# A change to a kernel

A Trainium2 kernel in raw Bass. Each change is traced through the code before it is run; then its result is given, and at the end why.

## The inputs

From the reference program:

~~~python
kernel_name = 'mk_recurrent_d2_jaxref_r8_d492d1'
~~~

The reference program's inputs, by name, type and shape:

~~~text
L0_attn_x: float32 [16, 256, 128]
L0_attn_A: float32 [64, 64]
L0_attn_Bw: float32 [64, 128]
L0_attn_Bb: float32 [64]
L0_attn_Cw: float32 [128, 64]
L0_attn_Cb: float32 [128]
L0_attn_Dw: float32 [128, 128]
L0_attn_Db: float32 [128]
L0_attn_W_ih: float32 [384, 128]
L0_attn_b_ih: float32 [384]
L0_attn_W_hh: float32 [384, 128]
L0_attn_b_hh: float32 [384]
L0_attn_proj_w: float32 [128, 128]
L0_attn_proj_b: float32 [128]
L0_attn_gate_w: float32 [2, 128]
L0_attn_gate_b: float32 [2]
L0_ffn_Wr: float32 [128, 8]
L0_ffn_W1: float32 [8, 128, 512]
L0_ffn_b1: float32 [8, 512]
L0_ffn_W2: float32 [8, 512, 128]
L0_ffn_b2: float32 [8, 128]
L1_attn_wq: float32 [1024, 128]
L1_attn_bq: float32 [1024]
L1_attn_wk: float32 [1024, 128]
L1_attn_bk: float32 [1024]
L1_attn_wv: float32 [1024, 128]
L1_attn_bv: float32 [1024]
L1_attn_wo: float32 [128, 1024]
L1_attn_bo: float32 [128]
L1_ffn_router_w: float32 [160, 128]
L1_ffn_expert_bias: float32 [160]
L1_ffn_w_gate: float32 [160, 64, 128]
L1_ffn_w_down: float32 [160, 128, 64]
L1_ffn_w_gate_shared: float32 [64, 128]
L1_ffn_w_down_shared: float32 [128, 64]
~~~

## The kernel

This version passes the check below. Parts that the changes do not touch are left out, as marked.

~~~python
from contextlib import ExitStack
import numpy as np
import concourse.bass as bass
from concourse import mybir
ALU = mybir.AluOpType
ACT = mybir.ActivationFunctionType
F32 = mybir.dt.float32
BF16 = mybir.dt.bfloat16
I32 = mybir.dt.int32
F32R = mybir.dt.float32r
U8 = mybir.dt.uint8
AX_X = mybir.AxisListType.X
P = 128
B, T = 16, 256
NTOK = B * T
NT = NTOK // P
NG = NTOK // 512
E0, F0 = 8, 512
# ... lines 19 to 24 stand in the diff
STEPS_ROUTING = 16
STEPS_RESIDENT = 0
EPS = 1e-5
HEADS, HD = 16, 64
PAIRS = HEADS // 2
E1, TOPK1, F1 = 160, 8, 64
SLOT_TILES = -(-(NTOK * TOPK1 // P + E1 // 2) // 8) * 8
# ... lines 32 to 36 left out
        self.sem, self.n = sem, 0
# ... lines 38 to 41 left out
def build(nc, x, gin_w, half_w, misc_w, cols, rows, b2, w1, b1, w2,
          attn_w, attn_cols, attn_rows, router, router_row, w_gate, w_down, shared_gate, shared_down,
          jcols, sel_w, iotas, out):
    with ExitStack() as ctx:
        def sb(name, shape, dt=F32):
            return ctx.enter_context(nc.sbuf_tensor(name, shape, dt))
        def bank(name):
            return ctx.enter_context(nc.psum_tensor(name, [P, 512], F32))
# ... lines 50 to 56 stand in the diff
        ln_sq = sb("ln_sq", [P, NT])
        ln_std = sb("ln_std", [P, NT])
        ln_rstd = sb("ln_rstd", [P, NT])
        eps_col = sb("eps_col", [P, 1])
        misc = sb("misc", [P, 612])
        ident, upper, ones = misc[:, 0:128], misc[:, 128:256], misc[:, 256:384]
        dwT, desc, rgT = misc[:, 384:512], misc[:, 512:520], misc[:, 520:530]
        slot_base = misc[:, 530:546]
        spare = misc[:, 546:610]
# ... lines 66 to 68 left out
        def sb(name, shape, dt=F32, stack=layer0):
            return stack.enter_context(nc.sbuf_tensor(name, shape, dt))
# ... lines 71 to 75 left out
        gin_bias = sb("gin_bias", [P, 4])
        gin = sb("gin", [P, 4, B, T])
# ... lines 78 to 94 stand in the diff
        th_zv = sb("th_zv", [P, 2, 16])
        cand = sb("cand", [P, 16])
# ... lines 97 to 105 left out
        x_all = x_tok[:, :, :].rearrange("p n d -> p (n d)")
        scr = second[:, :, :].rearrange("p n d -> p (n d)")
        scr2 = hist_s[:, :, :].rearrange("p b t -> p (b t)")
        layer0.close()
        def sb(name, shape, dt=F32):
            return ctx.enter_context(nc.sbuf_tensor(name, shape, dt))
# ... lines 112 to 116 left out
        w_high1 = under("w_high1", NTOK, [P, 2 * HEADS * HD], F32R)
# ... lines 118 to 123 left out
        w_high0 = under("w_high0", NTOK // 2, [P, 2 * HEADS * HD], F32R)
        att = sb("att", [P, NT, P])
        att_flat = att[:, :, :].rearrange("p n d -> p (n d)")
        w_qk_high = [w_high0[:, :], w_high1[:, :]]
        hsT = gate1[:, 0:NTOK]
# ... lines 129 to 135 stand in the diff
        place8 = sb("place8", [P, NT, TOPK1])
        slot = sb("slot", [P, NT, TOPK1], I32)
        w8 = sb("w8", [P, NT, TOPK1])
        top8 = sb("top8", [P, NT, TOPK1])
        pair_row = sb("pair_row", [1, 4 * P], U8)
# ... lines 141 to 149 stand in the diff
        rT = small[:, 0:E1]
        cnt_f, cnt_inc, cnt_even, first_odd = (small[:, E1 + E1 // 2 * k:E1 + E1 // 2 * (k + 1)] for k in range(4))
        sel_f = small[:, E1:E1 + 63]
        cnt_i = small[:, 3 * E1:3 * E1 + E1 // 2].bitcast(I32)
# ... lines 154 to 162 left out
        def sb(name, shape, dt=F32, stack=attn_stack):
            return stack.enter_context(nc.sbuf_tensor(name, shape, dt))
        xb = sb("xb", [P, 2 * P])
        xr = sb("xr", [P, 2, T], F32R)
        qT = sb("qT", [P, 2, 2, T], F32R)
        kT = sb("kT", [P, 2, 2, T], F32R)
# ... lines 169 to 177 stand in the diff
        attn_stack.close()
        def sb(name, shape, dt=F32):
            return ctx.enter_context(nc.sbuf_tensor(name, shape, dt))
        slots_x = xn_tok[:, 0:16, :].rearrange("p (u h s) d -> p u h (s d)", u=2, h=2)
# ... lines 182 to 189 left out
        ps_t = [bank("ps_t0"), bank("ps_t1")]
        ps_r, ps_n, ps_zv, ps_rows = ps_rec[0], ps_rec[1], ps_t[0], ps_t[1]
        ps_qk, ps_v, ps_s, ps_ctx, ps_o = ps_rec[0], ps_rec[1], ps_up, ps_t[0], ps_t[1]
# ... lines 193 to 213 left out
        zeroed0 = sem("zeroed0")
# ... lines 215 to 217 left out
        scattered0 = [sem("scattered0_even"), sem("scattered0_odd")]
        gathered0 = [sem("rows0_gathered_even"), sem("rows0_gathered_odd")]
        rnn_ready = sem("rnn_ready")
# ... lines 221 to 228 left out
        x0_in = sem("x0_in")
        x0_turned = sem("x0_turned")
# ... lines 231 to 236 stand in the diff
        dve_step = sem("dve_step")
        silu_th = sem("silu_th")
# ... lines 239 to 300 left out
             "down1_done", "y_out", "y_stored"))
        recip_done = sem("recip_done")
# ... lines 303 to 310 stand in the diff
        @block.sync
        def _(sp):
            xd = x.rearrange("(n p) d -> p n d", p=P)
            for c in range(4):
                sp.dma_start(x_tok[:, 8 * c:8 * c + 8, :], xd[:, 8 * c:8 * c + 8, :]).then_inc(x_loaded[c], 16)
            sp.wait_ge(cleared, 1)
            for c in range(4):
                sp.wait_ge(x_loaded[c], 16)
            sp.wait_ge(consts_loaded, 16 * 7)
# ... lines 320 to 328 stand in the diff
                    .then_inc(x0_in, 16)
# ... lines 330 to 342 stand in the diff
                sp.dma_start(dst, src).then_inc(consts_loaded, 16)
            sp.wait_ge(y_ready, NG)
            sp.wait_ge(zeroed, 16 * (SLOTS // 1024))
            for dst, src in ((aw[:, :, :], attn_w.rearrange("p (k n) -> p k n", k=4)),
                             (acols[:, :, :], attn_cols.rearrange("p (k n) -> p k n", k=2)),
                             (sg_w[:, :], shared_gate), (sd_w[:, :], shared_down),
                             (arows[:, :], attn_rows.partition_broadcast(P))):
                sp.dma_start(dst, src).then_inc(attn_loaded, 16)
            sp.wait_ge(x1_ready, NG)
# ... lines 352 to 355 left out
            sp.dma_start(par_dram.rearrange("(p c) -> p c", p=P), tile_edge[:, :]).then_inc(table_stored, 16)
# ... lines 357 to 366 left out
            def load_slots(it, h, u):
                sp.dma_start(slots_x[:, u, h, :].rearrange("p (s d) -> p s d", d=P),
                             xs_dram[bass.ds(it * 1024 + h * 512, 512), :].rearrange("(s p) d -> p s d", p=P)) \
                    .then_inc(x_in[h][u], 16)
            def store_rows(it, h):
                sp.wait_ge(y_out[h], it + 2)
                sp.dma_start(ys_dram[bass.ds(it * 1024 + h * 512, 512), :].rearrange("(s p) d -> p s d", p=P),
# ... lines 374 to 386 left out
            for h in range(2):
                sp.sem_inc(y_stored[h], 16)
# ... lines 389 to 397 left out
            for g in range(NG):
                sp.wait_ge(y1_done, g + 2)
                sp.dma_start(outd[:, 4 * g:4 * g + 4, :], x_tok[:, 4 * g:4 * g + 4, :]).then_inc(stored, 16)
            sp.wait_ge(stored, 16 * NG)
# ... lines 402 to 407 left out
        def _(pool):
            nc.gpsimd.memset(zeros[:, :], 0.0).then_inc(cleared, 1)
            def load_expert(e):
                pool.dma_start(w1_sb[:, e % 2, :], w1[e]).then_inc(w1_loaded[e % 2], 16)
                pool.dma_start(w2_sb[:, e % 2, :, :], w2[e].rearrange("(c p) d -> p c d", p=P)) \
                    .then_inc(w2_loaded[e % 2], 16)
            load_expert(0)
            load_expert(1)
            pool.wait_ge(xn_ready, 4)
            pool.wait_ge(cleared, 1)
# ... lines 418 to 424 stand in the diff
                    pool.wait_ge(rnn_ready, STEPS_ROUTING + n * 6 // 5 - 2)
                for k in range(2):
# ... lines 427 to 447 stand in the diff
                pool.wait_ge(y_used, g + 1)
# ... lines 449 to 453 left out
            nc.gpsimd.tensor_tensor(w_low[:, :], w_qk, w_qk_high[0].bitcast(F32), ALU.subtract).then_inc(w_split, 1)
            pool.wait_ge(zeroed, 16 * (SLOTS // 1024))
            for n in range(NT):
                pool.wait_ge(slots_ready, n // 8 + 1)
                for k in range(TOPK1):
# ... lines 459 to 462 left out
                    nc.gpsimd.indirect_dma_start(xs_dram, bass.IndirectOffsetOnAxis(ap=slot[:, n, k:k + 1], axis=0),
                                                 xn_tok[:, n, :], None).then_inc(scattered[k % 2], 16)
            for h in range(2):
                pool.wait_ge(y_stored[h], 16 * (NBODY + 1))
            for i in range(NT * TOPK1):
                if i >= 16:
                    pool.wait_ge(acc1_used, i - 15)
                    if i % 2 == 0:
                        pool.wait_ge(tr_done, 2 * HB * PAIRS + (i - 16) // 2)
                if i >= 3:
                    pool.wait_ge(gathered[(i - 3) % 16], 16 * ((i - 3) // 16 + 1))
                nc.gpsimd.indirect_dma_start(rows_g[:, i % 16, :], None, ys_dram,
                                             bass.IndirectOffsetOnAxis(
                                                 ap=slot[:, i // TOPK1, i % TOPK1:i % TOPK1 + 1], axis=0)) \
                    .then_inc(gathered[i % 16], 16)
        @block.scalar
        def _(act):
# ... lines 480 to 484 left out
            act.dma_start(b2_sb[:, :], b2.partition_broadcast(P)).then_inc(consts_loaded, 16)
# ... lines 486 to 493 stand in the diff
                nc.scalar.activation(ln_std[:, :], ln_sq[:, :], ACT.Sqrt, bias=eps_col[:, :], scale=1.0 / P) \
# ... lines 495 to 499 left out
            def gin_out(g):
                act.wait_ge(turned, g + 1)
                nc.scalar.copy(xnT[:, 512 * g:512 * g + 512], ps_t[g % 2][:, :]).then_inc(xnT_ready, 1)
# ... lines 503 to 509 left out
            for c in range(4):
                square(0, scr2, c)
                if c == 0:
                    nc.scalar.activation(ln_rstd[:, NT - 1:NT], eps_col[:, :], ACT.Sqrt)
# ... lines 514 to 517 left out
            for g in (NG - 2, NG - 1):
# ... lines 519 to 530 left out
            def rows_out(g):
                act.wait_ge(x0_turned, g + 1)
                nc.scalar.copy(slots0_xT[:, :], ps_rows[:, 0:256]).then_inc(x0T_ready, 1)
            def unit(e, g):
                for j, chunks in enumerate(((0,), (1, 2), (3,), ())):
                    step(STEPS_BEFORE + g * 4 + j)
                    for c in chunks:
                        act.wait_ge(up_ready, g * 4 + c + 1)
                        if c >= 2:
                            act.wait_ge(down_done, g * 4 + c - 1)
                        nc.scalar.activation(h_sb[:, c % 2, :], ps_up[c % 2][:, 0:256], ACT.Gelu,
                                             bias=b1_sb[:, bass.ds(e * 4 + c, 1)]).then_inc(gelu_ready, 1)
                rows_out(g + 1)
            act.wait_ge(consts_loaded, 16 * 7)
            nc.scalar.activation(h_sb[:, 0, 0:16], ident[:, 0:16], ACT.Gelu)
            with act.Fori(0, STEPS_BEFORE // 4) as u:
# ... lines 547 to 549 left out
            with act.Fori(0, E0) as e:
                with act.Fori(0, UNITS0) as i:
                    unit(e, e * UNITS0 + i)
            with act.Fori((STEPS_BEFORE + STEPS_MOE) // 4, T // 4) as u:
                for j in range(4):
                    step(u * 4 + j)
            for g in range(NG):
# ... lines 557 to 561 left out
                if g < 4:
                    act.wait_ge(acc_final, 8 * g + 8)
                    nc.scalar.activation(sil[:, 1024 * g:1024 * g + 1024],
                                         xn_tok[:, 8 * g:8 * g + 8, :].rearrange("p n d -> p (n d)"), ACT.Tanh,
# ... lines 566 to 573 left out
            for g in range(NG):
                act.wait_ge(turned, NG + g + 1)
                nc.scalar.copy(xnT[:, 512 * g:512 * g + 512], ps_t[g % 2][:, :]).then_inc(xnT_ready, 1)
# ... lines 577 to 580 left out
            nc.scalar.mul(acols[:, 0, :], acols[:, 0, :], HD ** -0.5).then_inc(wq_scaled, 1)
# ... lines 582 to 586 left out
            def copy_inputs(b, x):
                nc.scalar.activation(xb[:, :], xnT[:, bass.ds((b % B) * T, T)], ACT.Identity).then_inc(xb_ready, 1)
            def inputs_high(b, x):
                nc.scalar.activation(xr[:, 0, :], xnT[:, bass.ds((b % B) * T, T)], ACT.Identity).then_inc(xr_high, 1)
            def qk_out(p, j, x, waits):
# ... lines 592 to 594 left out
                nc.scalar.activation(qT[:, j % 2, 0, :], ps_qk[:, 0:T], ACT.Identity, bias=acols[:, 0, j:j + 1])
                nc.scalar.activation(kT[:, j % 2, 0, :], ps_qk[:, T:2 * T], ACT.Identity, bias=acols[:, 1, j:j + 1]) \
# ... lines 597 to 603 left out
            def gate_y1(m):
                act.wait_ge(acc1_used, m * 32)
                act.wait_ge(y1_done, m)
                nc.scalar.activation(th_y.rearrange("p (n d) -> p n d", d=P), xn_tok[:, bass.ds(m * 4 - 4, 4), :],
# ... lines 608 to 613 left out
            def exps(p, j, a, waits):
# ... lines 615 to 617 left out
                for i in range(2):
                    nc.scalar.activation(probs[:, a, i, :], ps_s[a][:, T * i:T * i + T], ACT.Exp,
                                         bias=negmax[:, a, i:i + 1],
                                         accum_out=sums[:, j % 4, i, a:a + 1]).then_inc(exp_done, 1)
            def attend(b, x, first):
                for j in range(PAIRS):
                    p = b * PAIRS + j
                    early = first and j == 0
                    qk_out(p + 1, (j + 1) % PAIRS, x, not early)
                    if j == PAIRS - 2:
                        inputs_high(b + 1, x)
                    if j == PAIRS - 1:
# ... lines 630 to 641 left out
            def attend_half(b0, x):
# ... lines 643 to 646 left out
                if x:
                    act.wait_ge(q_mm, b0 * PAIRS + 1 + 2 * x)
# ... lines 649 to 651 left out
                qk_out(b0 * PAIRS, 0, x, False)
# ... lines 653 to 655 left out
                rsums_out((b0 + HB) * PAIRS - 1, True)
                probs_out((b0 + HB) * PAIRS - 1, 1, True)
# ... lines 658 to 661 left out
            act.sem_inc(y_out[0], 1)
# ... lines 663 to 665 left out
            def rows0_out(it):
                act.wait_ge(down1_done[0], it + 1)
                act.wait_ge(y_stored[0], 16 * (it + 1))
                nc.scalar.copy(slots_y[:, 0, :], ps_t[0][:, :]).then_inc(y_out[0], 1)
# ... lines 670 to 681 left out
            for g in range(NG):
# ... lines 683 to 686 left out
            gate_y1(NG)
        @block.tensor
        def _(pe):
            pe.wait_ge(consts_loaded, 16 * 7)
            def turn(g, layer=0):
                pe.wait_ge(xn_ready, 4 * layer + g // 2 + 1)
# ... lines 693 to 699 stand in the diff
                if g + 1 < NG:
                    turn(g + 1)
                pe.wait_ge(xnT_ready, g + 1)
                for k, dst in enumerate((ps_up[0][:, :], ps_up[1][:, :], ps_y[:, 0, :], ps_y[:, 1, :])):
                    if g:
                        pe.wait_ge(gin_act if k < 2 else gin_dve, 2 * (g - 1) + k % 2 + 1)
                    nc.tensor.matmul(dst, ginw[:, 128 * k:128 * k + 128], xnT[:, 512 * g:512 * g + 512],
# ... lines 707 to 711 left out
            last.then_inc(logits_ready, 1)
            def rank_sums(k):
# ... lines 714 to 720 stand in the diff
            def input_r(t):
                nc.tensor.matmul(ps_r[:, 0:16], ident, gin[:, 0, :, t], start=True, stop=False, skip_group_check=True)
            def input_zv(t):
                nc.tensor.matmul(ps_zv[:, 0:32], ident, gin[:, 1:3, :, t], start=True, stop=False,
                                 skip_group_check=True)
            def step(t, early=None, late=None):
                pe.wait_ge(rnn_ready, t + 1)
# ... lines 728 to 746 left out
            def turn_rows(g):
                pe.wait_ge(x0_in, 16 * (g + 1))
# ... lines 749 to 755 stand in the diff
                    pe.wait_ge(x0T_ready, g + 1)
                    pe.wait_ge(w1_loaded[wbuf], 16 * (ep + 1))
# ... lines 758 to 761 left out
            def down(g, ep, wbuf, j):
                pe.wait_ge(gelu_ready, g * 4 + j + 1)
                if j == 0:
                    pe.wait_ge(w2_loaded[wbuf], 16 * (ep + 1))
                    pe.wait_ge(y0_out, g + 1)
# ... lines 767 to 770 left out
                last.then_inc(down_done, 1)
            def unit(g, ep, wbuf):
# ... lines 773 to 775 left out
                t = STEPS_BEFORE + g * 4
# ... lines 777 to 781 left out
            pe.wait_ge(gin_act, 2 * NG)
            pe.wait_ge(gin_dve, 2 * NG)
            pe.wait_ge(rnn_ready, 1)
# ... lines 785 to 795 left out
            with pe.Fori(STEPS_ROUTING // 4, STEPS_BEFORE // 4) as u:
# ... lines 797 to 799 left out
            with pe.Fori(0, E0 // 2) as ep:
                for half in range(2):
                    with pe.Fori(0, UNITS0) as i:
                        unit((ep * 2 + half) * UNITS0 + i, ep, half)
            with pe.Fori((STEPS_BEFORE + STEPS_MOE) // 4, T // 4) as u:
                for j in range(4):
                    step(u * 4 + j)
            pe.wait_ge(rnn_ready, T + 1)
            pe.wait_ge(ssm_ready, T + 1)
            pe.wait_ge(x0T_ready, UNITS0 * E0 + 1)
            for g in range(NG):
# ... lines 811 to 813 left out
                for n in range(4 * g, 4 * g + 4):
                    b, h = n // 2, n % 2
                    ssm, rnn = (bank[:, 128 * (n % 4):128 * (n % 4) + 128] for bank in (ps_up[g % 2], ps_t[g % 2]))
# ... lines 817 to 821 left out
            for g in range(NG):
# ... lines 823 to 825 left out
            for n in range(NT):
                pe.wait_ge(xnT_ready, NG + n // 4 + 1)
# ... lines 828 to 843 left out
            for n in range(NT):
                dst = (ps_rec[n % 2])[:, 0:E1]
                if n >= 2:
                    pe.wait_ge(place_read, n - 1)
                nc.tensor.matmul(dst, tiles_ahead[:, n:n + 1].to_broadcast([65, P]), tile_tot, start=True, stop=False)
                nc.tensor.matmul(dst, upper_b, chosen[:, n, :], start=False, stop=True).then_inc(place_mm, 1)
            pe.wait_ge(place_read, NT)
            def three_passes(dst, left, right):
                for k, (a_, b_) in enumerate(((0, 0), (0, 1), (1, 0))):
                    last = nc.tensor.matmul(dst, left[a_], right[b_], start=(k == 0), stop=(k == 2))
# ... lines 854 to 874 left out
            def both_scores(j):
                for i in range(2):
                    for k, (a_, b_) in enumerate(((0, 0), (0, 1), (1, 0))):
# ... lines 878 to 884 left out
            def turn_probs(h, p, a, waits):
# ... lines 886 to 888 left out
                for kc in range(2):
                    for i in range(2):
                        last = nc.tensor.transpose(ps_y[:, a, T * kc + P * i:T * kc + P * i + P],
                                                   probs[:, a, i, P * kc:P * kc + P], ident)
                last.then_inc(tr_done, 1)
            def turn_rsums(p, last_v):
                pe.wait_ge(recip_done, p + 1)
                pe.wait_ge(v_ready, last_v)
                for i in range(2):
                    last = nc.tensor.transpose(ps_v[:, T + P * i:T + P * i + P],
                                               rsums[:, i, :, :].rearrange("p a d -> p (a d)"), ident)
# ... lines 900 to 921 left out
            def attend(b, x, first):
                for j in range(PAIRS):
# ... lines 924 to 932 left out
                    if not (first and j < 2):
                        project(p - 2, (j - 2) % PAIRS, None if first else b)
                    if not early:
                        pe.wait_ge(rsumsT_ready, p)
                    v_mm_(b + (j + 1) // PAIRS, (j + 1) % PAIRS, p + 1, x)
                    if not early:
                        values(p - 1, (j - 1) % PAIRS, x, not (first and j == 1))
                    turn_probs(p * 2, p, 0, not early)
                    qk_mm(b + (j + 2) // PAIRS, (j + 2) % PAIRS, p + 2, x)
            words = pair_row[:, :].bitcast(I32)
            def turn_slots(i, u, h):
                pe.wait_ge(x_in[h][u % 2], 16 * (i + u // 2 + 1))
                for s in range(4):
                    last = nc.tensor.transpose(ps_rec[h][:, P * s:P * s + P], slots_x[:, u % 2, h, P * s:P * s + P], ident)
# ... lines 947 to 949 left out
            def load_word(it, h):
                pe.reg_mov(last_word[h], next_word[h])
                pe.reg_load(next_word[h], words[0:1, bass.ds(it * 2 + h, 1)])
# ... lines 953 to 957 left out
            def up1(it, h):
                pairs = pairs_of(next_word[h])
                pe.wait_ge(xT_ready[h], it + 1)
                for s in range(4):
                    last = nc.tensor.matmul(ps_up[h][:, P * s:P * s + P], slots_xT[:, h, P * s:P * s + P],
                                            gate1[:, bass.ds(pairs[s] * P, P)], start=True, stop=True)
                last.then_inc(up1_done[h], 1)
            def turn_hidden(it, h):
                pe.wait_ge(silu1_done[h], it + 1)
                for s in range(4):
                    last = nc.tensor.transpose(ps_y[:, h, P * s:P * s + P], hid[:, h, P * s:P * s + P], ident)
                last.then_inc(h_turned[h], 1)
            def down_1(it, h, reg):
# ... lines 971 to 973 left out
                for s in range(4):
                    last = nc.tensor.matmul(ps_t[h][:, P * s:P * s + P], hidT[:, h, P * s:P * s + P],
                                            down1[:, :, :].rearrange("p k n -> p (k n)")[:, bass.ds(pairs[s] * P, P)],
# ... lines 977 to 994 left out
            def attend_half(b0, x):
                pe.wait_ge(w_split, x + 1)
                qk_mm(b0, 0, b0 * PAIRS, x)
                v_mm_(b0, 0, b0 * PAIRS, x)
                qk_mm(b0, 1, b0 * PAIRS + 1, x)
# ... lines 1000 to 1002 left out
                p = (b0 + HB) * PAIRS
                turn_rsums(p - 1, p + 1 + x)
                turn_probs(2 * p - 1, p - 1, 1, True)
                project(p - 2, PAIRS - 2, None)
# ... lines 1007 to 1009 left out
                values(p - 1, PAIRS - 1, x, True)
# ... lines 1011 to 1016 left out
                project(p - 1, PAIRS - 1, None)
            attend_half(0, 0)
            pe.wait_ge(v_ready, HB * PAIRS + 1)
            pe.wait_ge(rsumsT_ready, HB * PAIRS)
# ... lines 1021 to 1031 left out
            def shared_down_mm(g):
# ... lines 1033 to 1035 left out
                for s in range(4):
                    n = 4 * g + s
                    last = nc.tensor.matmul(ps_t[g % 2][:, P * s:P * s + P], hsT[0:F1, P * n:P * n + P], sd_w[:, :],
# ... lines 1039 to 1042 left out
            for g in range(NG):
# ... lines 1044 to 1049 left out
            shared_down_mm(NG - 1)
            pe.wait_ge(shared_ready, NG)
# ... lines 1052 to 1055 left out
            pe.wait_ge(y1_filled, NG)
            attend_half(HB, 1)
        @block.vector
        def _(dve):
            steps = Count(dve_done)
            def chain(ins):
                dve.wait_ge(dve_done, steps.raised_by(ins))
            def across(col, shape):
                return col.unsqueeze(len(shape) - 1).to_broadcast(shape)
            V = nc.vector
            chain(V.memset(eps_col[:, :], EPS))
            def centre(layer, c):
# ... lines 1068 to 1074 stand in the diff
                dve.wait_ge(squared, 4 + c + 1)
                red = V.tensor_reduce(ln_sq[:, s],
# ... lines 1077 to 1080 left out
            def scale_rows(layer):
                dve.wait_ge(std_ready, 4 + layer)
                chain(V.reciprocal(ln_rstd[:, :], ln_std[:, :]))
                for c in range(4):
                    s = slice(8 * c, 8 * c + 8)
                    V.tensor_tensor(xn_tok[:, s, :], xn_tok[:, s, :], across(ln_rstd[:, s], [P, 8, P]), ALU.mult) \
# ... lines 1087 to 1091 left out
                                AX_X, ALU.add).then_inc(var_ready, 1)
            def scale0(c):
# ... lines 1094 to 1100 stand in the diff
                chain(V.tensor_scalar(halfw[:, 0:768], halfw[:, 0:768], 0.5, None, ALU.mult))
                chain(V.tensor_tensor(gin_bias[:, 0:2], cols_sb[:, 0:2], cols_sb[:, 3:5], ALU.add))
# ... lines 1103 to 1126 left out
            for g in (NG - 2, NG - 1):
# ... lines 1128 to 1138 left out
            V.tensor_tensor(lg, psl[:, :, 0:8], across(col[0], wide), ALU.subtract).then_inc(routed0, 1)
            V.memset(hist_s[0:64, :, 0], 0.0).then_inc(ssm_ready, 1)
            V.memset(hist_g[:, :, 0], 0.0).then_inc(rnn_ready, 1)
            dve.sem_inc(y0_out, 1)
            def step(t):
# ... lines 1144 to 1160 left out
                V.scalar_tensor_tensor(out=hist_g[:, :, t + 1], in0=zg[:, :], scalar=0.5, in1=newn[:, :],
                                       op0=ALU.mult, op1=ALU.add).then_inc(rnn_ready, 1)
                dve.wait_ge(rnn_ready, t + 2)
# ... lines 1164 to 1167 left out
            def scale_probs():
                chain(V.reciprocal(col[1], col[0]))
                chain(V.tensor_tensor(lg, lg, across(col[1], wide), ALU.mult))
            def find_best(k):
                chain(V.tensor_reduce(col[2 + k], lg, AX_X, ALU.max))
                chain(V.tensor_tensor(eq, lg, across(col[2 + k], wide), ALU.is_equal))
# ... lines 1174 to 1176 left out
            def mark_best(k):
                ohk = oh[:, :, 8 * k:8 * k + 8]
                chain(V.tensor_tensor(ohk, eq, across(col[4], wide), ALU.is_equal))
# ... lines 1180 to 1189 left out
            kept, slot_f, lost = (scr[:, 2048 + 64 * k:2112 + 64 * k] for k in range(3))
# ... lines 1191 to 1194 left out
            def add_ranks():
                chain(V.tensor_tensor(a, a, ps_up[0][:, :], ALU.subtract))
                dve.wait_ge(ranks_ready, 2)
                chain(V.tensor_tensor(a, a, ps_up[1][:, :], ALU.add))
            def keep_ranks():
                chain(V.scalar_tensor_tensor(out=b_, in0=a, scalar=float(CAP0), in1=scr[:, 1024:1536],
# ... lines 1201 to 1205 left out
            def sum_experts(part, src):
                chain(V.tensor_reduce(part.rearrange("p (n k) -> p k n", k=2),
# ... lines 1208 to 1215 stand in the diff
            def weigh_kept():
                for k in range(2):
# ... lines 1218 to 1248 left out
            sum_experts(slot_f, a)
# ... lines 1250 to 1252 left out
            weigh_kept()
            def unit(e, g):
# ... lines 1255 to 1261 stand in the diff
            with dve.Fori(STEPS_ROUTING // 4, STEPS_BEFORE // 4) as u:
                for j in range(4):
                    step(u * 4 + j)
# ... lines 1265 to 1273 stand in the diff
                                       in1=xn_tok[:, n, :], op0=ALU.mult, op1=ALU.add).then_inc(acc_final, 1)
            with dve.Fori((STEPS_BEFORE + STEPS_MOE) // 4, (T - NT) // 4) as u:
                for j in range(4):
                    step(u * 4 + j)
# ... lines 1278 to 1284 stand in the diff
                    at = (n // 2, slice(128 * (n % 2), 128 * (n % 2) + 128))
                    last = V.scalar_tensor_tensor(out=gin[:, 2, at[0], at[1]],
                                                  in0=ps_t[g % 2][:, 128 * (n % 4):128 * (n % 4) + 128],
# ... lines 1288 to 1290 left out
                if g % 2 == 0:
                    q = slice(512 * g, 512 * g + 1024)
                    dve.wait_ge(silu_th, g // 2 + 1)
                    V.scalar_tensor_tensor(out=sil[:, q], in0=sil[:, q], scalar=1.0,
                                           in1=xn_tok[:, :, :].rearrange("p n d -> p (n d)")[:, q],
# ... lines 1296 to 1308 left out
            for k in range(3):
                chain(V.tensor_copy(part_b, rrow))
                last = V.tensor_copy(bias_b[32 * k:32 * k + 1, :], part_b)
                if k < 2:
                    chain(V.tensor_tensor(rrow, rrow, part_b, ALU.subtract))
# ... lines 1314 to 1320 left out
            dve.wait_ge(sil_ready, NG // 2)
            dve.wait_ge(x1_ready, NG)
# ... lines 1323 to 1345 left out
            chain(V.tensor_scalar(cnt_i, cnt_f, float(P - 1), None, ALU.add))
# ... lines 1347 to 1352 left out
            chain(V.tensor_tensor(cnt_f, cnt_inc, cnt_f, ALU.subtract))
            chain(V.tensor_scalar(offs2[:, :, 0], cnt_f, float(P), None, ALU.mult))
# ... lines 1355 to 1358 left out
            V.tensor_tensor(tile_tot[64:65, :], offs[64:65, :], bias_b[64:65, :], ALU.subtract).then_inc(offs_ready, 1)
# ... lines 1360 to 1377 left out
            def tile_table():
                dve.wait_ge(weights_done, 4 * TOPK1)
                for c in range(4):
                    chain(V.tensor_scalar(junk[:, c % 2, 0:E1 // 2], cnt_inc, jcol[:, c:c + 1], None, ALU.is_le))
                    last = V.tensor_reduce(tile_e[:, c:c + 1], junk[:, c % 2, 0:E1 // 2], AX_X, ALU.add)
                chain(last)
                chain(V.tensor_scalar(tile_e[:, :], tile_e[:, :], float(E1 // 2 - 1), None, ALU.min))
                V.tensor_copy(tile_u8[:, :], tile_e[:, :]).then_inc(table_ready, 1)
                for c in range(4):
                    last = V.scalar_tensor_tensor(out=junk[:, c % 2, 0:E1 // 2], in0=pair_iota, scalar=tile_e[:, c:c + 1],
                                                  in1=first_odd, op0=ALU.is_equal, op1=ALU.mult,
                                                  accum_out=tile_edge[:, c:c + 1])
                    chain(last)
                V.scalar_tensor_tensor(out=tile_edge[:, :], in0=jcol[:, :], scalar=-float(P), in1=tile_edge[:, :],
# ... lines 1392 to 1398 left out
            def add_row(m, t4, k):
                n = m * 4 + t4
                dve.wait_ge(gathered[(t4 % 2) * 8 + k], 16 * (m * 2 + t4 // 2 + 1))
                row = rows_g[:, (t4 % 2) * 8 + k, :]
                if k:
                    dve.wait_ge(acc1_used, m * 32 + t4 * 8 + k)
                V.scalar_tensor_tensor(out=xn_tok[:, n, :], in0=row, scalar=w8[:, n, k:k + 1],
                                       in1=xn_tok[:, n, :], op0=ALU.mult, op1=ALU.add).then_inc(acc1_used, 1)
            def output_part(m, k):
                q = bass.ds(m * 4 - 4, 4)
                th = th_y.rearrange("p (n d) -> p n d", d=P)
                if k == 0:
                    dve.wait_ge(y1_silu, m)
                    V.scalar_tensor_tensor(out=th, in0=th, scalar=1.0, in1=xn_tok[:, q, :],
# ... lines 1413 to 1416 left out
                else:
                    dve.wait_ge(y1_part, m * 2)
                    V.scalar_tensor_tensor(out=x_tok[:, q, :], in0=th, scalar=0.5, in1=x_tok[:, q, :],
                                           op0=ALU.mult, op1=ALU.add).then_inc(y1_done, 1)
            def inputs_low(b, x):
                dve.wait_ge(xr_high, b + 1 + x)
                V.tensor_tensor(xr[:, 1, :], xnT[:, bass.ds((b % B) * T, T)], xr[:, 0, :].bitcast(F32), ALU.subtract) \
                    .then_inc(xr_ready, 1)
            def qk_low(p, j, x):
                dve.wait_ge(qk_high, p + 1 + x)
                for k, dst in enumerate((qT, kT)):
# ... lines 1428 to 1438 left out
            def invert_sums(p, j):
                dve.wait_ge(exp_done, p * 4 + 4)
                V.reciprocal(inverse[:, :], sums[:, j % 4, :, :].rearrange("p i a -> p (i a)")).then_inc(inverse_done, 1)
                dve.wait_ge(inverse_done, p + 1)
                V.tensor_copy(rsums[:, :, :, :].rearrange("p i a d -> p (i a) d"),
                              inverse[:, :].unsqueeze(2).to_broadcast([P, 4, HD])).then_inc(recip_done, 1)
# ... lines 1445 to 1448 left out
            def output_out(b):
                dve.wait_ge(out_done, b * PAIRS + PAIRS)
# ... lines 1451 to 1504 left out
            dve.sem_inc(y_out[1], 1)
# ... lines 1506 to 1516 left out
            def rows1_out(it):
                dve.wait_ge(down1_done[1], it + 1)
                dve.wait_ge(y_stored[1], 16 * (it + 1))
                V.tensor_copy(slots_y[:, 1, :], ps_t[1][:, :]).then_inc(y_out[1], 1)
# ... lines 1521 to 1543 left out
            dve.wait_ge(y1_filled, NG)
            dve.sem_inc(y1_done, 1)
# ... lines 1546 to 1549 left out
def kernel(**inputs):
    import concourse.bacc as _bacc
    from concourse.bass_utils import run_bass_kernel_spmd as _run
    I = {k: np.asarray(v) for k, v in inputs.items()}
# ... lines 1554 to 1567 left out
    spare = np.array([[SLOTS0 + k * NTOK + n * P + p for n in range(NT) for k in range(2)] for p in range(P)], f)
# ... lines 1569 to 1601 left out
~~~

## The check

Each version is built for the chip and then run in the instruction-level simulator with its race detector on. The run must end, and the outputs must be finite and agree with the reference within bounds. A version can fail by a data race, a semaphore race, a deadlock, NaN or inf, wrong values, a read of memory that it has not written, or a refusal by the build. The simulator fills memory that was never written with NaN and refuses most reads of bytes that still belong to an earlier tile.

## Change 1, to the kernel above

~~~diff
--- before.py
+++ after.py
@@ -19,6 +19,7 @@
 FC = F0 // P
 CAP0 = int(NTOK * 1.25 / E0)
 SLOTS0 = 2 * CAP0 * E0
+W0 = P + 2
 UNITS0 = 2 * CAP0 // 256
 STEPS_MOE = UNITS0 * E0 * 4
 STEPS_BEFORE = 56
@@ -50,7 +51,10 @@
         def sem(name):
             return ctx.enter_context(nc.semaphore(name))
         x_tok = sb("x_tok", [P, NT, P])
-        xn_tok = sb("xn_tok", [P, NT, P])
+        xn_buf = sb("xn_buf", [P, NT * W0])
+        xn_tok = xn_buf[:, 0:NT * P].rearrange("p (n d) -> p n d", d=P)
+        xn_wide = xn_buf[:, :].rearrange("p (n d) -> p n d", d=W0)
+        xn0, xn0_ids = xn_wide[:, :, 0:P], xn_wide[:, :, P:W0].bitcast(I32)
         xnT = sb("xnT", [P, NTOK])
         ln_sum = sb("ln_sum", [P, NT])
         ln_mean = sb("ln_mean", [P, NT])
@@ -78,17 +82,17 @@
         hist_g = sb("hist_g", [P, B, T + 1])
         hist_s = sb("hist_s", [P, B, T + 1])
         b2_sb = sb("b2_sb", [P, E0 * P])
-        zeros = sb("zeros", [P, 1024])
+        zeros = sb("zeros", [P, 8 * W0])
         w1_sb = sb("w1_sb", [P, 2, F0])
         w2_sb = sb("w2_sb", [P, 2, FC, P])
         b1_sb = sb("b1_sb", [P, E0 * FC])
         h_sb = sb("h_sb", [P, 2, 256])
-        slots0_x = sb("slots0_x", [P, 2, P])
+        slots0_x = sb("slots0_x", [P, 2, W0])
         slots0_xT = sb("slots0_xT", [P, 256])
         slots0_y = sb("slots0_y", [P, 2, P])
         second = sb("second", [P, NT, P])
         slot_to = sb("slot_to", [P, NT, 2], I32)
-        slot_from = sb("slot_from", [P, NT, 2], I32)
+        row_ids = sb("row_ids", [P, 2, 2], I32)
         w0 = sb("w0", [P, NT, 2])
         gate = sb("gate", [P, NT, 2])
         th_r = sb("th_r", [P, 16])
@@ -129,7 +133,7 @@
         th_y = gate1[:, 0:512]
         w_low = under("w_low", 0, [P, 2 * HEADS * HD], F32R)
         aw = sb("aw", [P, 4, HEADS * HD])
-        acols = sb("acols", [P, 2, PAIRS])
+        acols = xn_buf[:, NT * P + 0:NT * P + 16].rearrange("p (k n) -> p k n", k=2)
         arows = sb("arows", [P, HEADS * HD + P])
         sg_w = sb("sg_w", [P, F1])
         sd_w = sb("sd_w", [F1, P])
@@ -141,9 +145,9 @@
         edge = sb("edge", [P, SLOT_TILES])
         iota = sb("iota", [P, P + E1 // 2])
         slot_iota, pair_iota = iota[:, 0:P], iota[:, P:P + E1 // 2]
-        jcol = sb("jcol", [P, 4])
-        tile_e = sb("tile_e", [P, 4])
-        tile_edge = sb("tile_edge", [P, 4])
+        jcol = xn_buf[:, NT * P + 16:NT * P + 20]
+        tile_e = xn_buf[:, NT * P + 20:NT * P + 24]
+        tile_edge = xn_buf[:, NT * P + 24:NT * P + 28]
         tile_u8 = sb("tile_u8", [P, 4], U8)
         rows_g = sb("rows_g", [P, 16, P])
         small = rows_g[:, :, :].rearrange("p n d -> p (n d)")
@@ -169,9 +173,9 @@
         v_sb = sb("v_sb", [P, 2, 2, P])
         probs = sb("probs", [P, 2, 2, T])
         probsT = sb("probsT", [P, 2, 2, T])
-        negmax = sb("negmax", [P, 2, 2])
-        sums = sb("sums", [P, 4, 2, 2])
-        inverse = sb("inverse", [P, 4])
+        negmax = xn_buf[:, NT * P + 28:NT * P + 32].rearrange("p (a i) -> p a i", a=2)
+        sums = xn_buf[:, NT * P + 32:NT * P + 48].rearrange("p (j i a) -> p j i a", j=4, i=2)
+        inverse = xn_buf[:, NT * P + 48:NT * P + 52]
         rsums = top8[:, :, :].rearrange("p n k -> p (n k)").rearrange("p (i a d) -> p i a d", i=2, a=2)
         rsumsT = sb("rsumsT", [P, T])
         ctxT = sb("ctxT", [P, 2 * P])
@@ -231,6 +235,8 @@
         x0T_ready = sem("x0T_ready")
         y0_out = sem("y0_out")
         y0_stored = sem("y0_stored")
+        ids_kept = sem("row_ids_kept")
+        rows_cleared = sem("rows_cleared")
         up_ready = sem("up_ready")
         gelu_ready = sem("gelu_ready")
         down_done = sem("down_done")
@@ -303,8 +309,8 @@
         inverse_done = sem("inverse_done")
         xs_dram = nc.dram_tensor("xs_dram", (SLOTS, P), F32, kind="Internal").ap()
         ys_dram = nc.dram_tensor("ys_dram", (SLOTS, P), F32, kind="Internal").ap()
-        xs0_dram = nc.dram_tensor("xs0_dram", (SLOTS0 + 2 * NTOK, P), F32, kind="Internal").ap()
-        ys0_dram = nc.dram_tensor("ys0_dram", (SLOTS0 + P, P), F32, kind="Internal").ap()
+        xs0_dram = nc.dram_tensor("xs0_dram", (SLOTS0 + 2 * NTOK, W0), F32, kind="Internal").ap()
+        ys0_dram = nc.dram_tensor("ys0_dram", (1 + 2 * NTOK, P), F32, kind="Internal").ap()
         pair_dram = nc.dram_tensor("pair_dram", (4 * P,), U8, kind="Internal").ap()
         par_dram = nc.dram_tensor("par_dram", (4 * P,), F32, kind="Internal").ap()
         block = ctx.enter_context(nc.Block())
@@ -320,9 +326,11 @@
             with sp.Fori(0, SLOTS0 // 1024) as i:
                 sp.dma_start(xs0_dram[bass.ds(i * 1024, 1024), :].rearrange("(p r) d -> p (r d)", p=P), zeros[:, :]) \
                     .then_inc(zeroed0, 16)
-            sp.dma_start(ys0_dram[SLOTS0:, :], zeros[:, 0:P]).then_inc(zeroed0, 16)
+            for i in range(2 * NTOK // 1024):
+                sp.dma_start(ys0_dram[1 + i * 1024:1025 + i * 1024, :].rearrange("(p r) d -> p (r d)", p=P),
+                             zeros[:, 0:1024]).then_inc(rows_cleared, 16)
             with sp.Fori(0, SLOTS // 1024) as i:
-                sp.dma_start(xs_dram[bass.ds(i * 1024, 1024), :].rearrange("(p r) d -> p (r d)", p=P), zeros[:, :]) \
+                sp.dma_start(xs_dram[bass.ds(i * 1024, 1024), :].rearrange("(p r) d -> p (r d)", p=P), zeros[:, 0:1024]) \
                     .then_inc(zeroed, 16)
             def load_unit(g):
                 sp.dma_start(slots0_x[:, :, :], xs0_dram[bass.ds(g * 256, 256), :].rearrange("(s p) d -> p s d", p=P)) \
@@ -330,13 +338,16 @@
             for k in range(2):
                 sp.wait_ge(scattered0[k], 16 * NT)
             load_unit(0)
-            sp.sem_inc(y0_stored, 16)
             with sp.Fori(0, UNITS0 * E0) as g:
                 sp.wait_ge(x0_turned, g + 1)
+                sp.wait_ge(ids_kept, g + 1)
                 load_unit((g + 1) % (UNITS0 * E0))
-                sp.wait_ge(y0_out, g + 2)
-                sp.dma_start(ys0_dram[bass.ds(g * 256, 256), :].rearrange("(s p) d -> p s d", p=P),
-                             slots0_y[:, :, :]).then_inc(y0_stored, 16)
+            sp.wait_ge(y0_stored, 32 * UNITS0 * E0)
+            for g in range(NG):
+                for k, dst in enumerate((xn_tok, second)):
+                    row = 1 + k * NTOK + 512 * g
+                    sp.dma_start(dst[:, 4 * g:4 * g + 4, :],
+                                 ys0_dram[row:row + 512, :].rearrange("(n p) d -> p n d", p=P)).then_inc(gathered0[k], 16)
             sp.wait_ge(x0_in, 16 * (UNITS0 * E0 + 1))
             sp.wait_ge(acc_final, NT)
             for dst, src in ((rT, router), (rrow, router_row), (jcol[:, :], jcols), (sel_f, sel_w), (iota[:, :], iotas)):
@@ -418,7 +429,7 @@
             nc.gpsimd.memset(hist_s[64:128, :, :], 2.0).then_inc(cleared, 1)
             pool.wait_ge(cleared, 2)
             pool.wait_ge(routed0, 3)
-            pool.wait_ge(zeroed0, 16 * (SLOTS0 // 1024 + 1))
+            pool.wait_ge(zeroed0, 16 * (SLOTS0 // 1024))
             pool.wait_ge(rnn_ready, STEPS_RESIDENT + 1)
             for n in range(NT):
                 if n >= 4:
@@ -427,21 +438,26 @@
                     if n:
                         pool.wait_ge(scattered0[k], 16 * n)
                     nc.gpsimd.indirect_dma_start(xs0_dram, bass.IndirectOffsetOnAxis(ap=slot_to[:, n, k:k + 1], axis=0),
-                                                 xn_tok[:, n, :], None).then_inc(scattered0[k], 16)
-            for e in range(2, E0):
-                pool.wait_ge(down_done, 4 * UNITS0 * (e - 1))
-                load_expert(e)
-            for k in range(2):
-                pool.wait_ge(scattered0[k], 16 * NT)
-            pool.wait_ge(y0_stored, 16 * (UNITS0 * E0 + 1))
-            pool.wait_ge(rnn_ready, STEPS_BEFORE + STEPS_MOE + STEPS_RESIDENT + 1)
-            for n in range(NT):
-                for k, dst in enumerate((xn_tok, second)):
-                    if n:
-                        pool.wait_ge(gathered0[k], 16 * n)
-                    nc.gpsimd.indirect_dma_start(dst[:, n, :], None, ys0_dram,
-                                                 bass.IndirectOffsetOnAxis(ap=slot_from[:, n, k:k + 1], axis=0)) \
-                        .then_inc(gathered0[k], 16)
+                                                 xn_wide[:, n, :], None).then_inc(scattered0[k], 16)
+            def keep_ids(g):
+                pool.wait_ge(x0_in, 16 * (g + 1))
+                nc.gpsimd.tensor_copy(row_ids[:, :, :], slots0_x[:, :, P:W0].bitcast(I32)).then_inc(ids_kept, 1)
+            pool.wait_ge(rows_cleared, 16 * (2 * NTOK // 1024))
+            for g in range(UNITS0 * E0):
+                if g:
+                    pool.wait_ge(y0_stored, 32 * g)
+                keep_ids(g)
+                pool.wait_ge(y0_out, g + 2)
+                pool.wait_ge(ids_kept, g + 1)
+                for c in range(2):
+                    k = (g % UNITS0 * 2 + c) // (CAP0 // P)
+                    if c:
+                        pool.wait_ge(y0_stored, 32 * g + 16)
+                    nc.gpsimd.indirect_dma_start(ys0_dram, bass.IndirectOffsetOnAxis(ap=row_ids[:, c, k:k + 1], axis=0),
+                                                 slots0_y[:, c, :], None).then_inc(y0_stored, 16)
+                if (g + 1) % UNITS0 == 0 and (g + 1) // UNITS0 + 1 < E0:
+                    pool.wait_ge(down_done, 4 * (g + 1))
+                    load_expert((g + 1) // UNITS0 + 1)
             for g in range(NG):
                 tok = slice(512 * g, 512 * g + 512)
                 pool.wait_ge(sil_ready, g // 2 + 1)
@@ -486,8 +502,8 @@
             act.dma_start(b1_sb[:, :], b1).then_inc(consts_loaded, 16)
             def square(layer, scratch, c):
                 act.wait_ge(centred, 4 * layer + c + 1)
-                nc.scalar.activation(scratch[:, 1024 * c:1024 * c + 1024],
-                                     xn_tok[:, 8 * c:8 * c + 8, :].rearrange("p n d -> p (n d)"),
+                nc.scalar.activation(scratch[:, 1024 * c:1024 * c + 1024].rearrange("p (n d) -> p n d", d=P),
+                                     (xn0, xn_tok)[layer][:, 8 * c:8 * c + 8, :],
                                      ACT.Square).then_inc(squared, 1)
             def deviation(layer):
                 act.wait_ge(var_ready, 4 + layer)
@@ -693,7 +709,7 @@
                 if g >= 2:
                     pe.wait_ge(xnT_ready, NG * layer + g - 1)
                 for s in range(4):
-                    last = nc.tensor.transpose(ps_t[g % 2][:, 128 * s:128 * s + 128], xn_tok[:, 4 * g + s, :], ident)
+                    last = nc.tensor.transpose(ps_t[g % 2][:, 128 * s:128 * s + 128], (xn0, xn_tok)[layer][:, 4 * g + s, :], ident)
                 last.then_inc(turned, 1)
             turn(0)
             for g in range(NG):
@@ -714,7 +730,7 @@
                 pe.wait_ge(routed0, 2)
                 nc.tensor.matmul(ps_up[k][:, :], (ones, upper)[k], scr[:, 1024:1536], start=True, stop=True) \
                     .then_inc(ranks_ready, 1)
-            warm_b = zeros[:, :].bitcast(BF16)
+            warm_b = zeros[:, 0:1024].bitcast(BF16)
             def keep_warm(n):
                 for _ in range(n):
                     nc.tensor.matmul(ps_y[:, 1, :], warm_b[:, 0:P], warm_b[:, 0:512], start=True, stop=True)
@@ -749,7 +765,7 @@
                 if not isinstance(g, int):
                     pe.wait_ge(x0T_ready, g)
                 for s in range(2):
-                    last = nc.tensor.transpose(ps_rows[:, P * s:P * s + P], slots0_x[:, s, :], ident)
+                    last = nc.tensor.transpose(ps_rows[:, P * s:P * s + P], slots0_x[:, s, 0:P], ident)
                 last.then_inc(x0_turned, 1)
             def up(g, ep, wbuf, j):
                 if j == 0:
@@ -1068,7 +1084,7 @@
                 s = slice(8 * c, 8 * c + 8)
                 chain(V.tensor_reduce(ln_sum[:, s], x_tok[:, s, :], AX_X, ALU.add))
                 chain(V.tensor_scalar(ln_mean[:, s], ln_sum[:, s], 1.0 / P, None, ALU.mult))
-                V.tensor_tensor(xn_tok[:, s, :], x_tok[:, s, :], across(ln_mean[:, s], [P, 8, P]), ALU.subtract) \
+                V.tensor_tensor((xn0, xn_tok)[layer][:, s, :], x_tok[:, s, :], across(ln_mean[:, s], [P, 8, P]), ALU.subtract) \
                     .then_inc(centred, 1)
             def variance(c):
                 s = slice(8 * c, 8 * c + 8)
@@ -1094,7 +1110,7 @@
                 cols_c = slice(8 * c, 8 * c + 8)
                 dve.wait_ge(std_ready, c + 1)
                 chain(V.reciprocal(ln_rstd[:, cols_c], ln_std[:, cols_c]))
-                V.tensor_tensor(xn_tok[:, cols_c, :], xn_tok[:, cols_c, :], across(ln_rstd[:, cols_c], [P, 8, P]),
+                V.tensor_tensor(xn0[:, cols_c, :], xn0[:, cols_c, :], across(ln_rstd[:, cols_c], [P, 8, P]),
                                 ALU.mult).then_inc(xn_ready, 1)
             def gin_biases():
                 dve.wait_ge(consts_loaded, 16 * 7)
@@ -1208,8 +1224,7 @@
                                       src.rearrange("p (k e n) -> p k n e", k=2, e=8), AX_X, ALU.add))
             def place_slots():
                 chain(V.tensor_scalar(lost, kept, -1.0, 1.0, ALU.mult, ALU.add))
-                chain(V.scalar_tensor_tensor(out=slot_from[:, :, :].rearrange("p n k -> p (n k)"), in0=lost,
-                                             scalar=float(SLOTS0), in1=slot_f, op0=ALU.mult, op1=ALU.add))
+                chain(V.tensor_scalar(xn0_ids, spare.rearrange("p (n k) -> p n k", k=2), float(1 - SLOTS0), None, ALU.add))
                 chain(V.tensor_tensor(lost, lost, spare, ALU.mult))
                 V.tensor_tensor(slot_to[:, :, :].rearrange("p n k -> p (n k)"), lost, slot_f, ALU.add) \
                     .then_inc(routed0, 1)
@@ -1255,7 +1270,7 @@
                 for j in range(4):
                     step(STEPS_BEFORE + g * 4 + j)
                 dve.wait_ge(down_done, g * 4 + 4)
-                dve.wait_ge(y0_stored, 16 * (g + 1))
+                dve.wait_ge(ids_kept, g + 1)
                 V.tensor_tensor(slots0_y[:, :, :], ps_y[:, 0, 0:256].rearrange("p (s d) -> p s d", d=P),
                                 b2_sb[:, bass.ds(e * P, P)].unsqueeze(1).to_broadcast([P, 2, P]), ALU.add) \
                     .then_inc(y0_out, 1)
@@ -1265,9 +1280,9 @@
             with dve.Fori(0, E0) as e:
                 with dve.Fori(0, UNITS0) as i:
                     unit(e, e * UNITS0 + i)
-            def sum_rows(n):
+            def sum_rows(n, group):
                 for k in range(2):
-                    dve.wait_ge(gathered0[k], 16 * (n + 1))
+                    dve.wait_ge(gathered0[k], 16 * (group + 1))
                 V.tensor_scalar(xn_tok[:, n, :], xn_tok[:, n, :], w0[:, n, 0:1], None, ALU.mult).then_inc(row_scaled, 1)
                 dve.wait_ge(row_scaled, n + 1)
                 V.scalar_tensor_tensor(out=xn_tok[:, n, :], in0=second[:, n, :], scalar=w0[:, n, 1:2],
@@ -1278,7 +1293,7 @@
             with dve.Fori((T - NT) // 4, T // 4) as u:
                 for j in range(4):
                     step(u * 4 + j)
-                    sum_rows((u - (T - NT) // 4) * 4 + j)
+                    sum_rows((u - (T - NT) // 4) * 4 + j, u - (T - NT) // 4)
             for g in range(NG):
                 for n in range(4 * g, 4 * g + 4):
                     dve.wait_ge(y_scaled, n + 1)
~~~

### Trace

1. Hunks in order. `W0` = 130. `xn_tok` becomes a dense view of `xn_buf` (4160 words), with strided views `xn0` and `xn0_ids`. `zeros` grows to 1040 words, `slots0_x` to [P,2,130]; `row_ids` replaces `slot_from`. `acols`, `jcol`, `tile_e`, `tile_edge`, `negmax`, `sums` and `inverse` move into words 4096 to 4147 of `xn_buf`. Semaphores `ids_kept` and `rows_cleared` are new. `xs0_dram` rows are 130 wide; `ys0_dram` has 1+8192 rows. sp clears `ys0_dram`, no longer stores units, and issues the gathers. Pool scatters outputs by row id and interleaves expert loads. ACT, PE and DVE use `xn0` in layer 0. `place_slots` writes ids. DVE `unit` waits on `ids_kept`. `sum_rows` waits by group.

2. Constants: CAP0 = 4096*1.25/8 = 640, SLOTS0 = 10240, UNITS0 = 5, 40 units, STEPS_MOE = 160. The xs0 clear moves 1024*130 = 133120 words against 128*1040 = 133120, so shapes agree. The ys0 clear takes rows 1 to 8192 in eight transfers of 1024 rows from `zeros[:, 0:1024]`. Row 0 is uncleared; the gathers start at row 1, so nobody reads it.

3. Are the ids right? The host's `spare` is SLOTS0 + k*NTOK + n*P + p. Adding 1-SLOTS0 gives 1 + k*4096 + n*128 + p, in range 1 to 8192 and exact in fp32. The DVE output is int32 in SBUF, shape [P,32,2], the same as the input view. `chain` waits for it before `routed0`, and pool waits `routed0` 3 before scattering `xn_wide[:, n, :]`, so both words travel with the row. `lost*spare` overwrites only `lost`.

4. Which id does a tile use? For g%5 = 0, k is 0,0; for g%5 = 2, tiles 4 and 5 give k = 0 then 1; for g%5 = 4, k is 1,1. This fits expert blocks of 1280 slots split 640/640. The slot formula's lines are left out. Unfilled slots carry id 0 and go to row 0. Several lanes of one scatter then repeat row 0; the Trainium skill's DMA page says one writer's data stays, and that row is unread. A lost pick's ys0 row keeps its cleared zero.

5. `row_ids` and `slots0_x`: `keep_ids(g)` waits `x0_in` 16(g+1), copies on Pool between SBUF tensors and increments `ids_kept`. Pool then waits `ids_kept` g+1 before the indirect DMA reads it. sp waits `x0_turned` g+1 and `ids_kept` g+1 before overwriting `slots0_x`. Load g+1 therefore starts only after both consumers of load g, and only one increment of `x0_in` is in flight. The previous scatter's read of `row_ids` ends by the wait `y0_stored` 32g.

6. `slots0_y`: DVE unit g no longer waits on `y0_stored`. Can it overwrite rows still being scattered? `ids_kept` g+1 is raised after pool passed `y0_stored` 32g, that is, after both scatters of unit g-1. For g = 0 the value is 1 with no earlier store. At g = 39 pool needed 1248, which is 39 full pairs. The transitive order holds. Within a unit, c=1 waits 32g+16, so `y0_stored` never has two DMAs in flight.

7. Cycle question. Unit 0: load 0, `ids_kept` 1, DVE writes and `y0_out` reaches 2 (it starts at 1), and two scatters bring `y0_stored` to 32. Then `keep_ids(1)` needs load 1, which needs `x0_turned` 1 and `ids_kept` 1. Middle unit 20: load 21 needs `ids_kept` 21, which needs `y0_stored` 640, from unit 19. PE's turn for unit 21 belongs to unit 20, judged by ACT's `rows_out(g + 1)` inside `unit`. Last unit: load 40 modulo 40 needs `ids_kept` 40, available. PE's unit body is partly left out, but no cycle appears.

8. Expert loads: g=4 waits `down_done` 20 and loads expert 2; g=9 loads 3; g=29 loads 7; g=34 gives 8, refused by `< E0`. Values equal the old 4*5*(e-1). Expert 2 is needed at unit 10, long after unit 4.

9. The moved tail: words 4096 to 4159 belong to token tile 31 of `xn_wide`. `acols` is loaded after `y_ready` NG, `jcol` after `acc_final`; both follow `scattered0` 16*NT. Offsets 0-15, 16-19, 20-23, 24-27, 28-31, 32-47 and 48-51 are disjoint, and layer 1's `xn_tok` ends at 4096. Space: +256+64+16-256+16 bytes, less what the moved tensors held, so no growth worth summing.

10. The gathers. sp waits `y0_stored` 32*40 = 1280, so all scatters have landed and `scr` (alias of `second`) is past its routing readers, because `y0_out` follows them on DVE. Rows for g: 1 + k*4096 + 512g, 512 rows to tiles 4g..4g+3, correct. The loop is
`sp.dma_start(dst[:, 4 * g:4 * g + 4, :], ...).then_inc(gathered0[k], 16)`
with no wait between trips. So eight DMAs can be in flight on `gathered0[0]` and eight on `gathered0[1]`.

11. Who waits? `dve.wait_ge(gathered0[k], 16 * (group + 1))`, values 16, 32, ..., 128. Does value 16 prove that group 0 landed? Each DMA posts up to sixteen single increments, one per engine as its share lands. The Trainium skill's DMA page ("Why a DMA increments its semaphore by 16") warns that with two DMAs in flight on one semaphore, a wait for 16(k+1) can be filled by later DMAs' early completions; completion is not FIFO per issuing engine. Group 0 with 15 engines and group 1 with one engine gives 16, while a share of tile 0..3 is missing. Only the last wait, 128, is sound.

12. Does another line close it? The old pool loop had `if n: pool.wait_ge(gathered0[k], 16 * n)` before each issue; that is removed. DVE reaches `sum_rows(0)` at step T-NT = 224, eight steps beyond 216, but `rnn_ready` carries no word from these DMAs. Nothing on sp before the first DVE wait raises another semaphore for group 0. Elsewhere the printed code uses one semaphore per concurrent load (`x_loaded[c]`, `x_in[h][u]`) or waits for the total, as with `stored`, so no printed line vouches for this pattern. The numbers would likely be right by timing; the ordering is unproven.

13. Weighing: ids, shapes, buffer reuse and the interlocks of pool, sp and DVE hold. The remaining fault is the intermediate wait on `gathered0` with up to eight unordered DMAs contributing, which the race detector should meet at the first group's wait. It is named a semaphore race, with the data race on `xn_tok` as its consequence. The doubt is whether the detector takes DMAs of one issuing queue as ordered.

Verdict before the run: it fails with a semaphore race (chance of passing: 23 in 100).

### Result

The version failed with a semaphore race.

~~~text
SemaphoreRace: DVE (I-10698) waits for semaphore $132 rows0_gathered_even >= 16, which can be met by SP (I-122) (incremented it to 16) and also by SP (I-136) (incremented it to 128): on hardware the wait may pass after either.
~~~

## Trying a fix

Steps 10 to 12 found this: SP's I-122 brings `rows0_gathered_even` to 16, yet I-136 (to 128, seven groups later at two gathers each) is unordered against DVE's wait I-10698. Each gather needs a wait for its predecessor on `gathered0[k]`; that keeps the grouped waits and both semaphores.

~~~diff
--- before.py
+++ after.py
@@ -347,4 +347,6 @@
                 for k, dst in enumerate((xn_tok, second)):
                     row = 1 + k * NTOK + 512 * g
+                    if g:
+                        sp.wait_ge(gathered0[k], 16 * g)
                     sp.dma_start(dst[:, 4 * g:4 * g + 4, :],
                                  ys0_dram[row:row + 512, :].rearrange("(n p) d -> p n d", p=P)).then_inc(gathered0[k], 16)
~~~

Gather g+1 of either semaphore is now issued only after all 16(g+1) counted increments, so each DVE wait has one meaning, odd semaphore included. The final count stays 128, and the new waits depend only on gathers already issued, so no cycle arises. The remaining risk is a second fault hidden by the first, such as repeated row 0 in the scatters, the reused tail of `xn_buf`, or a left-out reader. The interlocks traced earlier make success likely. Chance of passing: 83 in 100.

The patched version passed the check.

The run confirms that one wait per gather clears the reported race and that no second fault shows in the simulator; the patched version was not run on a chip. The patch cures the fault: a later gather is now issued after the increments that DVE's wait counts. It gives up the overlap of up to eight gathers per semaphore. Both `xn_tok` and `second` are covered, and no other printed line shows the same slip.

## Why change 1 failed

The Trainium skill's DMA page gives the rule: with two DMAs in flight on one semaphore, engine completions of the later one can fill the count meant for the earlier, and completion is not FIFO per issuing engine. Before the change, Pool's `pool.wait_ge(gathered0[k], 16 * n)` held each gather back. By that page a chip could be harmed too: DVE could scale rows not yet landed.

The trace in hindsight. The verdict before the run was right. Steps 10 to 12 decided it and hold. Recounted: 8 trips of 16 give 128, 40 units of 32 give 1280, and 224 is eight steps beyond 216. Step 4 leaned on the left-out slot formula and step 7 on left-out lines of PE's `unit`; step 10 took the end of `scr`'s readers partly from unseen lines. The result settles step 13's doubt: the checker does not take these DMAs of one issuing queue as ordered. The patched version keeps the row ids, the moved tail and the Pool interlocks unchanged, and they passed in that simulator run.

To carry over. When a change drops the wait between DMAs that share a semaphore, check every consumer's wait on a partial total of it. Such a wait proves that the earlier DMAs landed only if the later ones are ordered after that wait or after the increments that it counts.
